# A change to a kernel

A Trainium2 kernel in Tile for eight cores. Each change is traced through the code before it is run; then its result is given, and at the end why.

## The inputs

From the reference program:

~~~python
kernel_name = 'mk_seq_preln_d1_jaxref_r8_823598'
_drawn_inputs = setup_float32
def setup_float32(seed: int=0):
    np.random.seed(seed)
    _w = jnp.asarray
    def _L0_attn_setup():
        import jax, jax.numpy as jnp
        import numpy as np
        B, S, D = (2, 256, 128)
        N_HEADS, N_KV_HEADS = (16, 4)
        HEAD_DIM = D // N_HEADS
        KV_GROUPS = N_HEADS // N_KV_HEADS
        ROPE_BASE = 10000.0
        def _apply_rope(t, cos, sin):
            t1, t2 = jnp.split(t, 2, axis=-1)
            return jnp.concatenate([t1 * cos - t2 * sin, t1 * sin + t2 * cos], axis=-1)
        key = jax.random.key(0)
        ks = jax.random.split(key, 5)
        s = 0.02
        return {'x': jax.random.normal(ks[0], (B, S, D), dtype=jnp.float32), 'wq': jax.random.normal(ks[1], (D, D), dtype=jnp.float32) * s, 'wk': jax.random.normal(ks[2], (D, N_KV_HEADS * HEAD_DIM), dtype=jnp.float32) * s, 'wv': jax.random.normal(ks[3], (D, N_KV_HEADS * HEAD_DIM), dtype=jnp.float32) * s, 'wo': jax.random.normal(ks[4], (D, D), dtype=jnp.float32) * s}
    _L0_attn_in = _L0_attn_setup()
    def _L0_ffn_setup():
        import jax, jax.numpy as jnp
        import numpy as np
        B, S, H, E, K, I = (1, 64, 128, 16, 4, 128)
        ALPHA, LIMIT = (1.702, 7.0)
        key = jax.random.key(0)
        ks = jax.random.split(key, 7)
        return {'hidden_states': jax.random.normal(ks[0], (B, S, H), jnp.float32), 'router_w': jax.random.normal(ks[1], (H, E), jnp.float32) * 0.02, 'router_b': jax.random.normal(ks[2], (E,), jnp.float32) * 0.02, 'gate_up_proj': jax.random.normal(ks[3], (E, H, 2 * I), jnp.float32) * 0.02, 'gate_up_bias': jax.random.normal(ks[4], (E, 2 * I), jnp.float32) * 0.02, 'down_proj': jax.random.normal(ks[5], (E, I, H), jnp.float32) * 0.02, 'down_bias': jax.random.normal(ks[6], (E, H), jnp.float32) * 0.02}
    _L0_ffn_in = _L0_ffn_setup()
    _d = {'L0_attn_x': _L0_attn_in['x'], 'L0_attn_wq': _L0_attn_in['wq'], 'L0_attn_wk': _L0_attn_in['wk'], 'L0_attn_wv': _L0_attn_in['wv'], 'L0_attn_wo': _L0_attn_in['wo'], 'L0_ffn_router_w': _L0_ffn_in['router_w'], 'L0_ffn_router_b': _L0_ffn_in['router_b'], 'L0_ffn_gate_up_proj': _L0_ffn_in['gate_up_proj'], 'L0_ffn_gate_up_bias': _L0_ffn_in['gate_up_bias'], 'L0_ffn_down_proj': _L0_ffn_in['down_proj'], 'L0_ffn_down_bias': _L0_ffn_in['down_bias']}
    _x0 = _d['L0_attn_x']
    _d['L0_attn_x'] = jax.random.normal(jax.random.fold_in(jax.random.key(0), 1), (8, 512, 128), dtype=_x0.dtype)
    del _x0
    return _d
def setup_float32(seed=0):
    import zlib
    import numpy as np
    out = dict(_drawn_inputs(seed))
    spreads = {}
    factors = {'L0_attn_wq': 8.0,
     'L0_attn_wk': 8.0,
     'L0_attn_wv': 8.0,
     'L0_attn_wo': 8.0,
     'L0_ffn_router_w': 3.801,
     'L0_ffn_router_b': 8.0,
     'L0_ffn_gate_up_proj': 4.154,
     'L0_ffn_gate_up_bias': 8.0,
     'L0_ffn_down_proj': 4.079,
     'L0_ffn_down_bias': 5.573}
    for name, (base, spread) in spreads.items():
        noise = np.random.default_rng([zlib.crc32(name.encode()), seed]).standard_normal(out[name].shape)
        drawn = base * np.exp(spread * noise) if base else spread * noise
        out[name] = jnp.asarray(drawn.astype(out[name].dtype))
    for name, factor in factors.items():
        out[name] = (out[name] * factor).astype(out[name].dtype)
    return out
def setup_inputs():
    return {k: jnp.asarray(v).astype(jnp.bfloat16) for k, v in setup_float32(0).items()}
~~~

## The kernel

This version passes the check below. Lines that stand in the diff are not repeated here, as marked.

~~~python
# ... lines 1 to 13 stand in the diff
def input_shard_spec():
    return {"L0_attn_x": (("core_a", "core_b", "hbm"), None, None)}
def _rope_table():
# ... lines 17 to 169 stand in the diff
            nc.vector.tensor_tensor(an[:], O[:, :, 0:8], rc[:].unsqueeze(2).to_broadcast([128, 16, 8]), op=A.mult)
# ... lines 171 to 178 stand in the diff
            mv = rot.tile([128, 2], F32, name="mv")
            rs = rot.tile([128, 1], F32, name="rs")
            nc.vector.bn_stats(st[:], x1[:, qb])
            nc.vector.bn_aggr(mv[:], st[:])
            nc.gpsimd.tensor_scalar(out=rs[:], in0=mv[:, 1:2], scalar1=1e-5, scalar2=None, op0=A.add)
            nc.gpsimd.tensor_tensor(rs[:], rs[:], nhalf[:, 0:1], op=A.pow)
# ... lines 185 to 199 stand in the diff
            lg = rot.tile([128, n, 16], F32, name="lg")
            k1 = rot.tile([128, n, 16], I32, name="k1")
            key = rot.tile([128, n, 16], F32, name="key")
            nc.vector.tensor_copy(lg[:].rearrange("p n e -> p (n e)"), L)
            bits = lg[:].bitcast(I32)
            nc.vector.tensor_scalar(out=k1[:], in0=bits, scalar1=31, scalar2=15, op0=A.arith_shift_right,
                                    op1=A.bitwise_and)
# ... lines 207 to 213 stand in the diff
            z = rot.tile([128, n, 16], F32, name="z")
# ... lines 215 to 334 stand in the diff
~~~

## The check

Each version is built for the chip and then run in the instruction-level simulator with its race detector on. The run must end, and the outputs must be finite and agree with the reference within bounds. A version can fail by a data race, a semaphore race, a deadlock, NaN or inf, wrong values, a read of memory that it has not written, or a refusal by the build. The simulator fills memory that was never written with NaN and refuses most reads of bytes that still belong to an earlier tile. Tile gives a tile its slot at its first write; tiles of one tag take their slots in the order in which the code first writes them, while other ready work may be reordered; a deadlock over slots is found when the kernel is built.

## Change 1, to the kernel above

~~~diff
--- before.py
+++ after.py
@@ -1,13 +1,13 @@
 from concourse import mybir, bass
 from concourse.dve_ops import TENSOR_ADD_SAT
 import numpy as np
-import ml_dtypes
 A = mybir.AluOpType
 F = mybir.ActivationFunctionType
 BF = mybir.dt.bfloat16
 F32 = mybir.dt.float32
 I32 = mybir.dt.int32
 AX = mybir.AxisListType
+E = mybir.EngineType
 SCALE = float(1.0 / np.sqrt(np.float32(8.0)))
 ALPHA = 1.702
 SILU_MAX = float(7.0 * ALPHA / (1.0 + np.exp(-7.0 * ALPHA)))
@@ -17,153 +17,174 @@
     inv = 1.0 / 10000.0 ** (np.arange(4, dtype=np.float32) / np.float32(4))
     ang = np.arange(512, dtype=np.float32)[:, None] * inv[None, :]
     c, s = np.cos(ang), np.sin(ang)
-    t = np.concatenate([c, c, s, s], axis=1).astype(np.float32)
+    t = np.concatenate([c, c, -s, s], axis=1).astype(np.float32)
     return np.ascontiguousarray(t.reshape(4, 128, 16).transpose(1, 0, 2)).reshape(128, 64)
 def kernel(tc, ins, outs):
     nc = tc.nc
     x, out = ins["L0_attn_x"], outs[0]
-    rope_d = nc.inline_tensor(_rope_table(), name="rope_tab")
-    tie_d = nc.inline_tensor(np.tile(15 - np.arange(16, dtype=np.int32), (128, 4)), name="tie_tab")
+    tab = np.concatenate([_rope_table().view(np.int32), np.tile(15 - np.arange(16, dtype=np.int32), (128, 2))], axis=1)
+    tab_d = nc.inline_tensor(np.ascontiguousarray(tab), name="const_tab")
     with tc.sbuf_pool(name="sb", bufs=1) as sb, tc.sbuf_pool(name="rot", bufs=4) as rot, \
-            tc.psum_pool(name="ps", bufs=1) as ps:
+            tc.sbuf_pool(name="ptp", bufs=6) as ptp, tc.psum_pool(name="ps", bufs=1) as ps, \
+            tc.manual_schedule(engines={E.Activation}):
         x_sb = sb.tile([128, 4, 128], BF, name="x_sb")
         win = sb.tile([128, 192], BF, name="win")
-        wall = sb.tile([128, 352], BF, name="wall")
+        wall = sb.tile([128, 272], BF, name="wall")
         wo_sb = sb.tile([128, 128], BF, name="wo_sb")
         gu_sb = sb.tile([128, 16, 256], BF, name="gu_sb")
         wd_sb = sb.tile([128, 16, 128], BF, name="wd_sb")
-        gub = sb.tile([16, 256], BF, name="gub")
-        db = sb.tile([16, 128], BF, name="db")
+        gubp = sb.tile([128, 256], BF, name="gubp")
+        dbp = sb.tile([128, 128], BF, name="dbp")
         rw = sb.tile([128, 16], BF, name="rw")
         rb = sb.tile([1, 16], BF, name="rb")
-        cs = sb.tile([128, 4, 16], F32, name="cs")
-        tie = sb.tile([128, 4, 16], I32, name="tie")
+        ctab = sb.tile([128, 96], I32, name="ctab")
         ident = sb.tile([128, 128], BF, name="ident")
         cmat = sb.tile([128, 128], BF, name="cmat")
-        sel = sb.tile([16, 16, 128], BF, name="sel")
+        ind = sb.tile([128, 4, 128], BF, name="ind")
         ones = sb.tile([1, 128], BF, name="ones")
-        bg = sb.tile([128, 16], F32, name="bg")
         bu = sb.tile([128, 16], F32, name="bu")
         nhalf = sb.tile([128, 4], F32, name="nhalf")
+        warm = sb.tile([1, 1], F32, name="warm")
         xT = sb.tile([128, 512], BF, name="xT")
-        qk = sb.tile([128, 4, 5, 4, 32], BF, name="qk")
-        vaug = sb.tile([128, 4, 4, 9], BF, name="vaug")
-        qT = sb.tile([128, 5, 512], BF, name="qT")
+        qk = [sb.tile([128, 5, 4, 32], BF, name=f"qk{j}") for j in range(4)]
+        vaug = [sb.tile([128, 4, 9], BF, name=f"vaug{j}") for j in range(4)]
+        qT = [sb.tile([128, 5, 128], BF, name=f"qT{j}") for j in range(4)]
         st1 = sb.tile([128, 4, 6], F32, name="st1")
         mv1 = sb.tile([128, 4, 2], F32, name="mv1")
-        ve1 = sb.tile([128, 4], F32, name="ve1")
         rs1 = sb.tile([128, 4], F32, name="rs1")
         csr = sb.tile([128, 4, 16], F32, name="csr")
         x1 = sb.tile([128, 4, 128], F32, name="x1")
-        xn2T = sb.tile([128, 512], BF, name="xn2T")
-        wT = sb.tile([16, 512], BF, name="wT")
-        a_sb = sb.tile([128, 2, 8, 512], BF, name="a_sb")
-        o_sb = sb.tile([128, 4, 128], BF, name="o_sb")
-        ev = [sb.tile([128, 8, 256], BF, name=f"ev{i}") for i in range(2)]
+        xn2T = [sb.tile([128, 128], BF, name=f"xn2T{j}") for j in range(4)]
+        wpad = sb.tile([128, 4, 4, 32], BF, name="wpad")
+        wT = [sb.tile([128, 128], BF, name=f"wT{j}") for j in range(4)]
+        a_sb = sb.tile([128, 4, 4, 512], BF, name="a_sb")
+        s_sb = sb.tile([128, 4, 4, 512], BF, name="s_sb")
+        act = sb.tile([128, 4, 16, 128], BF, name="act")
+        o01 = sb.tile([128, 2, 128], BF, name="o01")
+        o2 = sb.tile([128, 128], BF, name="o2")
+        o3 = sb.tile([128, 128], BF, name="o3")
+        ev01 = sb.tile([128, 8, 256], BF, name="ev01")
+        ev2 = sb.tile([128, 8, 128], BF, name="ev2")
+        ev3 = sb.tile([128, 8, 128], BF, name="ev3")
         SC = [ps.tile([128, 2, 512], F32, name=f"SC{i}") for i in range(2)]
-        PV = [ps.tile([128, 512], F32, name=f"PV{i}") for i in range(2)]
+        PVB = ps.tile([128, 512], F32, name="PVB")
         M0 = ps.tile([128, 512], F32, name="M0")
-        M1 = ps.tile([128, 512], F32, name="M1")
+        U = [ps.tile([128, 512], F32, name=f"U{i}") for i in range(2)]
+        cs = ctab[:, 0:64].bitcast(F32).rearrange("p (a b) -> p a b", a=4)
+        tie = ctab[:, 64:96].rearrange("p (a b) -> p a b", a=2)
+        nc.vector.memset(nhalf[:], -0.5)
+        nc.vector.memset(gubp[:], 0.0)
+        nc.vector.memset(dbp[:], 0.0)
         nc.sync.dma_start(out=x_sb[:], in_=x[0].rearrange("(j p) d -> p j d", p=128))
         nc.scalar.dma_start(out=win[:, 0:128], in_=ins["L0_attn_wq"][:, :])
         nc.scalar.dma_start(out=win[:, 128:160], in_=ins["L0_attn_wk"][:, :])
-        nc.scalar.dma_start(out=win[:, 160:192], in_=ins["L0_attn_wv"][:, :])
-        nc.sync.dma_start(out=cs[:].rearrange("p a b -> p (a b)"), in_=rope_d[:, :])
+        nc.sync.dma_start(out=win[:, 160:192], in_=ins["L0_attn_wv"][:, :])
+        nc.sync.dma_start(out=ctab[:], in_=tab_d[:, :])
+        nc.scalar.activation(out=warm[:], in_=nhalf[0:1, 0:1], func=F.Exp)
         nc.sync.dma_start(out=wo_sb[:], in_=ins["L0_attn_wo"][:, :])
         nc.sync.dma_start(out=rw[:], in_=ins["L0_ffn_router_w"][:, :])
         nc.sync.dma_start(out=rb[:], in_=ins["L0_ffn_router_b"][:].unsqueeze(0))
-        nc.sync.dma_start(out=gub[:], in_=ins["L0_ffn_gate_up_bias"][:, :])
-        nc.sync.dma_start(out=db[:], in_=ins["L0_ffn_down_bias"][:, :])
-        nc.sync.dma_start(out=tie[:].rearrange("p a b -> p (a b)"), in_=tie_d[:, :])
+        for r in range(4):
+            nc.sync.dma_start(out=gubp[32 * r:32 * r + 4, :], in_=ins["L0_ffn_gate_up_bias"][4 * r:4 * r + 4, :])
         for i in range(2):
             nc.sync.dma_start(out=gu_sb[:, 8 * i:8 * i + 8, :],
                               in_=ins["L0_ffn_gate_up_proj"][8 * i:8 * i + 8].rearrange("e h f -> h e f"))
+        for r in range(4):
+            nc.sync.dma_start(out=dbp[32 * r:32 * r + 4, :], in_=ins["L0_ffn_down_bias"][4 * r:4 * r + 4, :])
         nc.sync.dma_start(out=wd_sb[:], in_=ins["L0_ffn_down_proj"].rearrange("e h f -> h e f"))
+        nc.vector.memset(cmat[:], -1.0 / 128)
         nc.gpsimd.memset(ident[:], 0.0)
         nc.gpsimd.affine_select(out=ident[:], in_=ident[:], pattern=[[1, 128]], base=0, channel_multiplier=-1,
                                 compare_op=A.not_equal, fill=1.0)
-        nc.vector.memset(cmat[:], -1.0 / 128)
         nc.gpsimd.affine_select(out=cmat[:], in_=cmat[:], pattern=[[1, 128]], base=0, channel_multiplier=-1,
                                 compare_op=A.not_equal, fill=127.0 / 128)
-        nc.vector.memset(nhalf[:], -0.5)
-        nc.vector.memset(qk[:], 0.0)
-        nc.vector.memset(qk[:, :, 4, :, 8:9], 1.0)
-        nc.vector.memset(vaug[:, :, :, 8:9], 1.0)
+        for j in range(4):
+            nc.vector.memset(qk[j][:], 0.0)
+            nc.vector.memset(qk[j][:, 4, :, 8:9], 1.0)
+            nc.vector.memset(vaug[j][:, :, 8:9], 1.0)
         nc.vector.memset(ones[:], 1.0)
-        nc.vector.memset(sel[:], 0.0)
         for j in range(4):
             nc.vector.bn_stats(st1[:, j], x_sb[:, j])
             nc.vector.bn_aggr(mv1[:, j], st1[:, j])
-        nc.vector.tensor_scalar(out=ve1[:], in0=mv1[:, :, 1], scalar1=1e-5, scalar2=None, op0=A.add)
-        nc.gpsimd.tensor_tensor(rs1[:], ve1[:], nhalf[:], op=A.pow)
-        nc.gpsimd.affine_select(out=sel[:], in_=sel[:], pattern=[[1, 16], [0, 128]], base=0, channel_multiplier=-1,
-                                compare_op=A.not_equal, fill=1.0)
+            if j == 0 or j == 3:
+                lo = 0 if j == 0 else 1
+                nc.gpsimd.tensor_scalar(out=rs1[:, lo:j + 1], in0=mv1[:, lo:j + 1, 1], scalar1=1e-5, scalar2=None,
+                                        op0=A.add)
+                nc.gpsimd.tensor_tensor(rs1[:, lo:j + 1], rs1[:, lo:j + 1], nhalf[:, lo:j + 1], op=A.pow)
+        xTp = U[0][:].bitcast(BF)
+        xTq = U[1][:].bitcast(BF)
+        nc.tensor.transpose(xTp[:, 0:128], x_sb[:, 0], ident[:])
         nc.tensor.matmul(M0[:, 0:192], lhsT=cmat[:], rhs=win[:], start=True, stop=True)
-        xTp = M1[:].bitcast(BF)
-        for j in range(4):
-            nc.tensor.transpose(xTp[:, 128 * j:128 * j + 128], x_sb[:, j], ident[:])
-        nc.scalar.activation(out=wall[:, 0:192], in_=M0[:, 0:192], func=F.Copy)
-        nc.scalar.activation(out=xT[:], in_=xTp[:, 0:512], func=F.Copy)
+        for j in range(1, 4):
+            nc.tensor.transpose(xTq[:, 128 * j:128 * j + 128], x_sb[:, j], ident[:])
         m0h = M0[:, 0:160].rearrange("p (h d) -> p h d", d=8)
-        wrh = wall[:, 192:352].rearrange("p (h d) -> p h d", d=8)
-        nc.vector.tensor_scalar(out=wrh[:, :, 0:4], in0=m0h[:, :, 4:8], scalar1=-1.0, scalar2=None, op0=A.mult)
-        nc.vector.tensor_copy(wrh[:, :, 4:8], m0h[:, :, 0:4])
-        nc.vector.tensor_tensor(csr[:], cs[:], rs1[:].unsqueeze(2).to_broadcast([128, 4, 16]), op=A.mult)
-        for j in range(4):
+        wrh = wall[:, 0:240].rearrange("p (h d) -> p h d", d=12)
+        nc.scalar.activation(out=xT[:, 0:128], in_=xTp[:, 0:128], func=F.Copy)
+        nc.scalar.activation(out=wrh[:, :, 4:12], in_=m0h, func=F.Copy)
+        nc.vector.tensor_copy(wrh[:, :, 0:4], m0h[:, :, 4:8])
+        nc.vector.tensor_copy(wall[:, 240:272], M0[:, 160:192])
+        nc.scalar.activation(out=xT[:, 128:512], in_=xTq[:, 128:512], func=F.Copy)
+        nc.vector.tensor_tensor(csr[:, 0], cs[:, 0], rs1[:, 0:1].to_broadcast([128, 16]), op=A.mult)
+        def qkv(j, T, evac):
             P = SC[j // 2][:, j % 2]
-            nc.tensor.matmul(P[:, 0:352], lhsT=xT[:, 128 * j:128 * j + 128], rhs=wall[:], start=True, stop=True)
+            nc.tensor.matmul(P[:, 0:272], lhsT=xT[:, 128 * j:128 * j + 128], rhs=wall[:], start=True, stop=True)
+            Ph = P[:, 0:240].rearrange("p (h d) -> p h d", d=12)
             t1 = rot.tile([128, 20, 8], F32, name="t1")
             t2 = rot.tile([128, 20, 8], F32, name="t2")
-            nc.vector.tensor_tensor(t1[:], P[:, 0:160].rearrange("p (h d) -> p h d", d=8),
+            nc.vector.tensor_tensor(t1[:], Ph[:, :, 4:12],
                                     csr[:, j, 0:8].unsqueeze(1).to_broadcast([128, 20, 8]), op=A.mult)
-            nc.vector.tensor_tensor(t2[:], P[:, 192:352].rearrange("p (h d) -> p h d", d=8),
+            nc.vector.tensor_tensor(t2[:], Ph[:, :, 0:8],
                                     csr[:, j, 8:16].unsqueeze(1).to_broadcast([128, 20, 8]), op=A.mult)
-            nc.vector.tensor_tensor(qk[:, j].rearrange("p c g d -> p (c g) d")[:, :, 0:8], t1[:], t2[:], op=A.add)
-            nc.vector.tensor_scalar(out=vaug[:, j, :, 0:8], in0=P[:, 160:192].rearrange("p (h d) -> p h d", d=8),
+            nc.vector.tensor_tensor(qk[j][:].rearrange("p c g d -> p (c g) d")[:, :, 0:8], t1[:], t2[:], op=A.add)
+            nc.vector.tensor_scalar(out=vaug[j][:, :, 0:8], in0=P[:, 240:272].rearrange("p (h d) -> p h d", d=8),
                                     scalar1=rs1[:, j:j + 1], scalar2=None, op0=A.mult)
-            T = (M0 if j % 2 == 0 else M1)[:].bitcast(BF)
             for c in range(5):
-                nc.tensor.transpose(T[:, 128 * c:128 * c + 128], qk[:, j, c].rearrange("p g d -> p (g d)"), ident[:])
+                nc.tensor.transpose(T[:, 128 * c:128 * c + 128], qk[j][:, c].rearrange("p g d -> p (g d)"), ident[:])
             src = T[:, 0:640].rearrange("p (c t) -> p c t", c=5)
-            nc.scalar.activation(out=qT[:, :, 128 * j:128 * j + 128], in_=src, func=F.Copy)
-        T = M0[:].bitcast(BF)
-        gub2 = gub[:].rearrange("e (i two) -> e two i", two=2)
-        nc.tensor.transpose(T[:, 0:16], gub2[:, 0, :], ident[0:16, 0:16])
-        nc.tensor.transpose(T[:, 16:32], gub2[:, 1, :], ident[0:16, 0:16])
-        nc.vector.tensor_scalar(out=bg[:], in0=T[:, 0:16], scalar1=ALPHA, scalar2=None, op0=A.mult)
-        nc.vector.tensor_scalar(out=bu[:], in0=T[:, 16:32], scalar1=1.0, scalar2=None, op0=A.add)
+            if evac == "a":
+                nc.scalar.activation(out=qT[j][:], in_=src, func=F.Copy)
+            else:
+                nc.vector.tensor_copy(qT[j][:], src)
         units = []
         for qb in range(4):
             for kb in [qb] + list(range(qb)):
                 for gp in range(2):
                     units.append((qb, kb, gp))
         PT = {}
-        def scores(u):
-            qb, kb, gp = units[u]
-            S = SC[u % 2]
+        nsc = [0]
+        def scores(qb, kb, gp):
+            S = SC[nsc[0] % 2]
+            nsc[0] += 1
             for gi in range(2):
                 g = 2 * gp + gi
-                nc.tensor.matmul(S[:, gi], lhsT=qT[32 * g:32 * g + 9, 4, 128 * kb:128 * kb + 128],
-                                 rhs=qT[32 * g:32 * g + 9, 0:4, 128 * qb:128 * qb + 128], start=True, stop=True)
-            p = rot.tile([128, 2, 4, 128], BF, name="PT")
-            PT[u] = p
+                nc.tensor.matmul(S[:, gi], lhsT=qT[kb][32 * g:32 * g + 9, 4, :],
+                                 rhs=qT[qb][32 * g:32 * g + 9, 0:4, :], start=True, stop=True)
+            p = ptp.tile([128, 2, 4, 128], BF, name="PT")
+            PT[(qb, kb, gp)] = p
             nc.scalar.activation(out=p[:].rearrange("p a c s -> p a (c s)"), in_=S[:], func=F.Exp, scale=SCALE)
             if kb == qb:
-                pv = p[:].rearrange("p a c s -> p (a c) s")
-                nc.gpsimd.affine_select(out=pv, in_=pv, pattern=[[0, 8], [1, 128]], base=0, channel_multiplier=-1,
+                pv_ = p[:].rearrange("p a c s -> p (a c) s")
+                nc.gpsimd.affine_select(out=pv_, in_=pv_, pattern=[[0, 8], [1, 128]], base=0, channel_multiplier=-1,
                                         compare_op=A.is_ge, fill=0.0)
-        def pv(u):
-            qb, kb, gp = units[u]
+        def pv(qb, kb, gp):
+            last_kb = (qb - 1) if qb > 0 else 0
             for gi in range(2):
                 g = 2 * gp + gi
                 for c in range(4):
                     h = 4 * c + g
-                    first = (kb == qb and gp == 0 and gi == 0 and c == 0)
-                    last_kb = (qb - 1) if qb > 0 else 0
-                    nc.tensor.matmul(PV[qb % 2][:, 9 * h:9 * h + 9], lhsT=PT[u][:, gi, c], rhs=vaug[:, kb, g],
-                                     start=first, stop=(kb == last_kb), skip_group_check=True)
-        def post(qb):
-            O = PV[qb % 2][:, 0:144].rearrange("p (h d) -> p h d", d=9)
+                    nc.tensor.matmul(PVB[:, 9 * h:9 * h + 9], lhsT=PT[(qb, kb, gp)][:, gi, c], rhs=vaug[kb][:, g],
+                                     start=(kb == qb and gp == 0 and gi == 0 and c == 0), stop=(kb == last_kb),
+                                     skip_group_check=True)
+        def attend(qb):
+            us = [un for un in units if un[0] == qb]
+            for i in range(len(us) + 2):
+                if i < len(us):
+                    scores(*us[i])
+                if i >= 2:
+                    pv(*us[i - 2])
+        def post(qb, late=False):
+            cp = (lambda o, i: nc.scalar.activation(out=o, in_=i, func=F.Copy)) if late else nc.vector.tensor_copy
+            O = PVB[:, 0:144].rearrange("p (h d) -> p h d", d=9)
             rc = rot.tile([128, 16], F32, name="rc")
             nc.vector.reciprocal(rc[:], O[:, :, 8])
             an = rot.tile([128, 16, 8], BF, name="an")
@@ -171,8 +192,7 @@
             T = M0[:].bitcast(BF)
             nc.tensor.transpose(T[:, 0:128], an[:].rearrange("p h d -> p (h d)"), ident[:])
             oT = rot.tile([128, 128], BF, name="oT")
-            nc.vector.tensor_copy(oT[:], T[:, 0:128])
-            yield
+            cp(oT[:], T[:, 0:128])
             nc.tensor.matmul(M0[:, 0:128], lhsT=oT[:], rhs=wo_sb[:], start=True, stop=True)
             nc.vector.tensor_tensor(x1[:, qb], M0[:, 0:128], x_sb[:, qb], op=A.add)
             st = rot.tile([128, 6], F32, name="st")
@@ -185,15 +205,13 @@
             xn = rot.tile([128, 128], BF, name="xn")
             nc.vector.tensor_scalar(out=xn[:], in0=x1[:, qb], scalar1=mv[:, 0:1], scalar2=rs[:, 0:1],
                                     op0=A.subtract, op1=A.mult)
-            yield
             nc.tensor.transpose(T[:, 0:128], xn[:], ident[:])
-            nc.vector.tensor_copy(xn2T[:, 128 * qb:128 * qb + 128], T[:, 0:128])
-            yield
-        def router(G):
+            cp(xn2T[qb][:], T[:, 0:128])
+        def router(G, late=False):
             n = len(G)
             L = M0[:, 0:16 * n]
             for i, qb in enumerate(G):
-                nc.tensor.matmul(L[:, 16 * i:16 * i + 16], lhsT=xn2T[:, 128 * qb:128 * qb + 128], rhs=rw[:],
+                nc.tensor.matmul(L[:, 16 * i:16 * i + 16], lhsT=xn2T[qb][:], rhs=rw[:],
                                  start=(i == 0), stop=False, skip_group_check=True)
                 nc.tensor.matmul(L[:, 16 * i:16 * i + 16], lhsT=ones[:], rhs=rb[:],
                                  start=False, stop=True, skip_group_check=True)
@@ -207,7 +225,6 @@
             nc.vector.tensor_tensor(k1[:], k1[:], tie[:, 0:n], op=A.bitwise_xor)
             nc.vector.scalar_tensor_tensor(out=key[:].bitcast(I32), in0=bits, scalar=-16, in1=k1[:],
                                            op0=A.bitwise_and, op1=A.bitwise_or)
-            yield
             m8 = rot.tile([128, n, 8], F32, name="m8")
             for i in range(n):
                 nc.vector.max(m8[:, i], key[:, i])
@@ -215,120 +232,126 @@
             t = rot.tile([128, n, 16], F32, name="t")
             nc.vector.tensor_tensor(z[:], key[:], m8[:, :, 0:1].to_broadcast([128, n, 16]), op=A.subtract)
             nc.scalar.activation(out=t[:], in_=z[:], func=F.Tanh, scale=0.5)
-            yield
             d = rot.tile([128, n, 16], F32, name="d")
             nc.vector.tensor_scalar(out=d[:], in0=t[:], scalar1=-1.0, scalar2=1.0, op0=A.mult, op1=A.add)
             nc.vector.reciprocal(d[:], d[:])
             nc.vector.scalar_tensor_tensor(out=d[:], in0=t[:], scalar=1.0, in1=d[:], op0=A.add, op1=A.mult)
+            s = rot.tile([128, n], F32, name="s")
             for i in range(n):
                 nc.vector.scalar_tensor_tensor(out=d[:, i], in0=key[:, i], scalar=m8[:, i, 3:4], in1=d[:, i],
                                                op0=A.is_ge, op1=A.mult)
-            s = rot.tile([128, n], F32, name="s")
             nc.vector.tensor_reduce(out=s[:], in_=d[:], axis=AX.X, op=A.add)
             nc.vector.reciprocal(s[:], s[:])
-            w = rot.tile([128, n, 16], BF, name="w")
-            nc.vector.tensor_tensor(w[:], d[:], s[:].unsqueeze(2).to_broadcast([128, n, 16]), op=A.mult)
-            yield
             T = M0[:].bitcast(BF)
             for i, qb in enumerate(G):
-                nc.tensor.transpose(T[0:16, 128 * i:128 * i + 128], w[:, i], ident[:])
-            nc.vector.tensor_copy(wT[:, 128 * G[0]:128 * G[0] + 128 * n], T[0:16, 0:128 * n])
-            yield
+                nc.vector.tensor_scalar(out=wpad[:, qb, :, 0:4], in0=d[:, i].rearrange("p (r k) -> p r k", k=4),
+                                        scalar1=s[:, i:i + 1], scalar2=None, op0=A.mult)
+            for i, qb in enumerate(G):
+                nc.tensor.transpose(T[:, 128 * i:128 * i + 128], wpad[:, qb].rearrange("p r k -> p (r k)"), ident[:])
+                if late:
+                    nc.scalar.activation(out=wT[qb][:], in_=T[:, 128 * i:128 * i + 128], func=F.Copy)
+                else:
+                    nc.vector.tensor_copy(wT[qb][:], T[:, 128 * i:128 * i + 128])
         gu2 = gu_sb[:].rearrange("p e (i two) -> p e two i", two=2)
-        def up(G, gi, p, bank):
-            T = 128 * len(G)
-            t0 = 128 * G[0]
-            for k in range(2):
-                nc.tensor.matmul(bank[:, k * T:(k + 1) * T], lhsT=gu2[:, 2 * p + k, 1, :], rhs=xn2T[:, t0:t0 + T],
+        nU = [0]
+        def ubank():
+            nU[0] += 1
+            return U[nU[0] % 2]
+        def up(qb, q):
+            B = ubank()
+            for k in range(4):
+                nc.tensor.matmul(B[:, 128 * k:128 * k + 128], lhsT=gu2[:, 4 * q + k, 1, :], rhs=xn2T[qb][:],
                                  start=(k == 0), stop=True, skip_group_check=True)
-            nc.vector.custom_op(TENSOR_ADD_SAT, out=a_sb[:, gi, p].rearrange("p (k t) -> p k t", k=2),
-                                in0=bank.rearrange("p (k t) -> p k t", k=2),
-                                in1=bu[:, 2 * p:2 * p + 2].unsqueeze(2).to_broadcast([128, 2, T]), s0=8.0, s1=-6.0)
-        def gate(G, gi, p, bank):
-            T = 128 * len(G)
-            t0 = 128 * G[0]
-            s = rot.tile([128, 2, T], BF, name="s_g")
-            for k in range(2):
-                nc.tensor.matmul(bank[:, k * T:(k + 1) * T], lhsT=gu2[:, 2 * p + k, 0, :], rhs=xn2T[:, t0:t0 + T],
-                                 start=(k == 0), stop=True, skip_group_check=True)
-            for k in range(2):
-                nc.scalar.activation(out=s[:, k], in_=bank[:, k * T:(k + 1) * T], func=F.Silu, scale=ALPHA,
-                                     bias=bg[:, 2 * p + k:2 * p + k + 1])
-            return s
-        def comb(G, gi, p, bank, s, dn):
-            T = 128 * len(G)
-            t0 = 128 * G[0]
-            for k in range(2):
-                nc.tensor.matmul(bank[:, k * T:(k + 1) * T], lhsT=sel[:, 2 * p + k, :], rhs=wT[:, t0:t0 + T],
-                                 start=(k == 0), stop=True, skip_group_check=True)
-            s2 = rot.tile([128, 2 * T], BF, name="s2")
-            nc.vector.scalar_tensor_tensor(out=s2[:], in0=s[:].rearrange("p k t -> p (k t)"), scalar=SILU_MAX,
-                                           in1=bank, op0=A.min, op1=A.mult)
-            act = rot.tile([128, 2, T], BF, name="act")
-            nc.vector.tensor_tensor(act[:].rearrange("p k t -> p (k t)"), s2[:], a_sb[:, gi, p], op=A.mult)
-            for k in range(2):
-                for i in range(len(G)):
-                    nc.tensor.matmul(dn[:, 128 * i:128 * i + 128], lhsT=act[:, k, 128 * i:128 * i + 128],
-                                     rhs=wd_sb[:, 2 * p + k, :], start=False, stop=(p == 7 and k == 1),
-                                     skip_group_check=True)
-        def moe(G, gi, banks_g, banks_w, dn, ups=None):
-            n = len(G)
-            for i, qb in enumerate(G):
-                nc.tensor.matmul(dn[:, 128 * i:128 * i + 128], lhsT=wT[:, 128 * qb:128 * qb + 128], rhs=db[:],
-                                 start=(i == 0), stop=False, skip_group_check=True)
-            for p in range(8):
-                if ups is not None:
-                    up(G, gi, p, ups)
-                s = gate(G, gi, p, banks_g[p % 2])
-                comb(G, gi, p, banks_w[p % 2], s, dn)
-                yield
-            nc.vector.scalar_tensor_tensor(out=o_sb[:, G[0]:G[0] + n].rearrange("p j d -> p (j d)"), in0=dn[:, 0:128 * n],
-                                           scalar=1.0 / ALPHA,
-                                           in1=x1[:, G[0]:G[0] + n].rearrange("p j d -> p (j d)"),
-                                           op0=A.mult, op1=A.add)
-        nc.vector.tensor_scalar(out=db[:], in0=db[:], scalar1=ALPHA, scalar2=None, op0=A.mult)
-        G0, G1 = [0, 1], [2, 3]
-        def chain_up():
-            for p in range(8):
-                up(G0, 0, p, M1[:])
-                yield
-        NU = len(units)
-        LAG = 2
-        queue = []
-        def pull(n):
-            while queue and n > 0:
-                try:
-                    next(queue[0])
-                    n -= 1
-                except StopIteration:
-                    queue.pop(0)
-        for u in range(NU + LAG):
-            if u < NU:
-                scores(u)
-            if u >= LAG:
-                v = u - LAG
-                pv(v)
-                qb = units[v][0]
-                if v + 1 == NU or units[v + 1][0] != qb:
-                    queue.append(post(qb))
-                    if qb == G0[-1]:
-                        queue.append(router(G0))
-                        queue.append(chain_up())
-                    if qb == G1[-1]:
-                        queue.append(router(G1))
-                pull(2)
-        pull(1000)
-        for _ in moe(G0, 0, [SC[0][:, 0], SC[0][:, 1]], [SC[1][:, 0], SC[1][:, 1]], PV[0][:]):
-            pass
-        for _ in moe(G1, 1, [SC[0][:, 0], SC[0][:, 1]], [SC[1][:, 0], SC[1][:, 1]], PV[1][:], ups=M1[:]):
-            pass
-        with tc.collective(replica_groups=[list(range(8))], shared_outs=[e[:] for e in ev], sems=2) as cc:
-            for i in range(2):
-                cc.remote_dma_broadcast_einops(ev[i][:], o_sb[:, 2 * i:2 * i + 2, :].rearrange("p j d -> p (j d)"),
-                                               remote_sem=cc.sems[i], repeat="R p f -> S p R f")
-            for i in range(2):
-                cc.wait_inc(cc.sems[i], 16, acquire=[ev[i][:]])
+            nc.vector.custom_op(TENSOR_ADD_SAT, out=a_sb[:, qb, q].rearrange("p (k t) -> p k t", k=4),
+                                in0=B[:].rearrange("p (k t) -> p k t", k=4),
+                                in1=bu[:, 4 * q:4 * q + 4].unsqueeze(2).to_broadcast([128, 4, 128]), s0=8.0, s1=-6.0)
+        gub2 = gubp[:].rearrange("e (i two) -> e two i", two=2)
+        def gates(qb):
+            for q in range(4):
+                nc.tensor.matmul(SC[q // 2][:, q % 2], lhsT=gub2[32 * q:32 * q + 4, 0, :],
+                                 rhs=ind[32 * q:32 * q + 4].rearrange("p e t -> p (e t)"),
+                                 start=True, stop=False, skip_group_check=True)
+            for q in range(4):
+                for k in range(4):
+                    nc.tensor.matmul(SC[q // 2][:, q % 2, 128 * k:128 * k + 128], lhsT=gu2[:, 4 * q + k, 0, :],
+                                     rhs=xn2T[qb][:], start=False, stop=True, skip_group_check=True)
+                if q % 2 == 1:
+                    nc.scalar.activation(out=s_sb[:, qb, q - 1:q + 1], in_=SC[q // 2][:], func=F.Silu, scale=ALPHA)
+        def comb(qb, q, pool_b):
+            B = ubank()
+            for k in range(4):
+                nc.tensor.matmul(B[:, 128 * k:128 * k + 128], lhsT=ind[32 * q:32 * q + 4, k, :],
+                                 rhs=wT[qb][32 * q:32 * q + 4, :], start=(k == 0), stop=True, skip_group_check=True)
+            s2 = rot.tile([128, 512], BF, name="s2")
+            nc.vector.scalar_tensor_tensor(out=s2[:], in0=s_sb[:, qb, q], scalar=SILU_MAX, in1=B[:],
+                                           op0=A.min, op1=A.mult)
+            (nc.gpsimd if pool_b else nc.vector).tensor_tensor(
+                act[:, qb, 4 * q:4 * q + 4].rearrange("p k t -> p (k t)"), s2[:], a_sb[:, qb, q], op=A.mult)
+        def down(qb, dn, o):
+            nc.tensor.matmul(dn, lhsT=wT[qb][:], rhs=dbp[:], start=True, stop=False, skip_group_check=True)
+            for e in range(16):
+                nc.tensor.matmul(dn, lhsT=act[:, qb, e], rhs=wd_sb[:, e, :], start=False, stop=(e == 15),
+                                 skip_group_check=True)
+            nc.vector.scalar_tensor_tensor(out=o, in0=dn, scalar=1.0 / ALPHA, in1=x1[:, qb], op0=A.mult, op1=A.add)
+        with tc.collective(replica_groups=[list(range(8))], shared_outs=[ev01[:], ev2[:], ev3[:]], sems=3) as cc:
+            Mb, U0b, U1b = M0[:].bitcast(BF), U[0][:].bitcast(BF), U[1][:].bitcast(BF)
+            qkv(0, Mb, "a")
+            nc.vector.tensor_tensor(csr[:, 1:4], cs[:, 1:4], rs1[:, 1:4].unsqueeze(2).to_broadcast([128, 3, 16]),
+                                    op=A.mult)
+            attend(0)
+            qkv(1, U0b, "v")
+            qkv(2, U1b, "v")
+            qkv(3, U0b, "v")
+            post(0)
+            attend(1)
+            nc.gpsimd.memset(ind[:], 0.0)
+            for r in range(4):
+                nc.gpsimd.affine_select(out=ind[:], in_=ind[:], pattern=[[-1, 4], [0, 128]], base=-32 * r,
+                                        channel_multiplier=1, compare_op=A.not_equal, fill=1.0)
+            nc.gpsimd.memset(wpad[:], 0.0)
+            nc.gpsimd.tensor_scalar(out=dbp[:], in0=dbp[:], scalar1=ALPHA, scalar2=None, op0=A.mult)
+            nc.tensor.transpose(U1b[:, 0:128], gub2[:, 1, :], ident[:])
+            nc.vector.tensor_scalar(out=bu[:].rearrange("p (r k) -> p r k", k=4),
+                                    in0=U1b[:, 0:128].rearrange("p (r k) -> p r k", k=32)[:, :, 0:4],
+                                    scalar1=1.0, scalar2=None, op0=A.add)
+            post(1)
+            attend(2)
+            router([0, 1])
+            for qb in (0, 1):
+                for q in range(4):
+                    up(qb, q)
+            gates(0)
+            gates(1)
+            post(2)
+            attend(3)
+            for qb in (0, 1):
+                for q in range(4):
+                    comb(qb, q, q % 2 == 1)
+                down(qb, M0[:, 0:128], o01[:, qb])
+            cc.remote_dma_broadcast_einops(ev01[:], o01[:].rearrange("p j d -> p (j d)"), remote_sem=cc.sems[0],
+                                           repeat="R p f -> S p R f")
+            router([2])
+            for q in range(4):
+                up(2, q)
+            gates(2)
+            post(3, late=True)
+            router([3], late=True)
+            for q in range(4):
+                comb(2, q, q % 2 == 1)
+            down(2, M0[:, 0:128], o2[:])
+            cc.remote_dma_broadcast_einops(ev2[:], o2[:], remote_sem=cc.sems[1], repeat="R p f -> S p R f")
+            gates(3)
+            for q in range(4):
+                up(3, q)
+            for q in range(4):
+                comb(3, q, False)
+            down(3, M0[:, 0:128], o3[:])
+            cc.remote_dma_broadcast_einops(ev3[:], o3[:], remote_sem=cc.sems[2], repeat="R p f -> S p R f")
+            cc.wait_inc(cc.sems[0], 16, acquire=[ev01[:]])
+            cc.wait_inc(cc.sems[1], 16, acquire=[ev2[:]])
+            cc.wait_inc(cc.sems[2], 16, acquire=[ev3[:]])
         o = out.rearrange("r (j p) d -> j p r d", p=128)
-        for i in range(2):
-            for jj in range(2):
-                (nc.sync if jj == 0 else nc.scalar).dma_start(out=o[2 * i + jj], in_=ev[i][:, :, 128 * jj:128 * jj + 128])
+        for jj in range(2):
+            nc.sync.dma_start(out=o[jj], in_=ev01[:, :, 128 * jj:128 * jj + 128])
+        nc.sync.dma_start(out=o[2], in_=ev2[:])
+        nc.sync.dma_start(out=o[3], in_=ev3[:])
~~~

### Trace

1. Hunks in order.
 - Header: `ml_dtypes` goes, `E` is new. The rope table becomes `[c, c, -s, s]`; rope and tie share one int32 `const_tab`.
 - Tiles: PT moves to pool `ptp` (6 slots). The Activation queue becomes `manual_schedule`. `wall` goes from 352 to 272; `gubp`, `dbp`, `ind`, `wpad`, `s_sb` and full-size `act` are new; `qk`, `vaug`, `qT`, `xn2T`, `wT` are per block. PSUM is SC x2, PVB, M0, U x2.
 - Setup: padded bias loads, `rs1` in two parts on Pool, `wall` with 12 columns per head.
 - `qkv`, `scores`, `pv`, `attend`, `post`, `router`: functions called in order, no generators.
 - MoE: `up`, `gates`, `comb`, `down` per 128-token block.
 - The body runs inside `tc.collective` with three semaphores and buffers `ev01`, `ev2`, `ev3`.

2. Space. PSUM: SC is two tiles of 2 x 2 KiB, so 4 banks; PVB, M0, U0, U1 make 8, exactly the eight that the Trainium skill's PSUM page gives. SBUF: `a_sb`, `s_sb`, `act` 16 KiB each, PT 12 KiB, `gu_sb` 8 KiB, `ev*` 8 KiB, `wd_sb` 4 KiB, and smaller tiles; about 110 KiB in all, far below the limit.

3. Rope. `wrh[:, :, 4:12]` holds (w1, w2) and `wrh[:, :, 0:4]` holds w2. So `Ph[:, :, 4:12]` = (x1, x2) and `Ph[:, :, 0:8]` = (x2, x1). With `csr[0:8]` = (c, c) and `csr[8:16]` = (-s, s), the sum is x1c - x2s and x2c + x1s, as the reference has it. Columns 240:272 of `wall` hold V; 20 x 12 = 240. Is any column of `wall` unwritten? ACT writes 4:12, VectorE 0:4 and the V part, so all 272 are written. ACT and VectorE both read bank M0; Tile serializes such a pair.

4. First norm. At j = 0, Pool computes `rs1[:, 0:1]`; at j = 3, `lo` = 1 gives `rs1[:, 1:4]`. `csr[:, 0]` is written before `qkv(0)`, `csr[:, 1:4]` before `qkv(1)`. The Pool operands are SBUF float32, and of `rs1` each core reads only partitions it wrote. `nhalf` is set before both the pow and the `warm` Exp. Closed.

5. Constant table. 64 + 32 = 96 int32 columns match `ctab`. `tie` has two blocks, and `router` is called with n = 2, 1, 1; `tie[:, 0:n]` stays inside.

6. Attention. `attend(0)`: two units, i = 0..3, pv at i = 2, 3. `attend(3)`: eight units, last pv at i = 9. In code order at most three PT tiles are live, with six slots. Only kb 0 and block 0 are needed by `attend(0)`; `qkv(1)` to `qkv(3)` precede `attend(1)`. `qkv(1)` overwrites `SC[0][:, 1]` after the Exp of the first unit, a tracked dependency. Does one PVB suffice? `post(0)` reads it before `attend(1)` in code, `post(1)` before `attend(2)`, `post(2)` before `attend(3)`. The sole start=True per block is the first issued matmul, so it clears the bank's bits once and the later heads overwrite and then add.

7. Biases. `gubp` and `dbp` are memset to zero, then rows 32r..32r+3 are loaded. `ind`: p - 32r - e = 0 gets 1, so row 32r + e is one in slot e, all else zero. `bu` after the transpose takes columns 32r + k, which is expert 4r + k; the 128 rows of `gubp` are all written, so no NaN enters. U1 was last used by `qkv(2)`, whose copy is tracked.

8. `gates`. For q = 0..3 the K = 4 matmul at partition 32q, with 512 columns of `ind`, sets the whole bank to the bias with start=True. Then four K = 128 matmuls at 128 columns each add onto set bits. The Silu with scale ALPHA gives silu(ALPHA(g + b)), what the former `bg` gave. Could a different row tile collide in one bank? Each bank sees one 32-row tile, then full-array matmuls, whose rows include that tile; the PSUM page warns of different row tiles of one tiling mode, and no two such tiles write one bank here. Start partitions 0/32/64/96 are those the tensor page names.

9. `comb` and `up`. `ubank` alternates U1, U0. In `comb` the lhsT `ind[32q:32q+4, k, :]` selects row 32q + k of `wT`, the weight of expert 4q + k. Banks recur at q and q + 2, where the row tile differs, but the VectorE read of `B` lies between, and Tile waits on it. The first matmul of a bank starts, the others write disjoint columns with clear bits.

10. `router`. `wpad` is zeroed on Pool before `router([0, 1])`; VectorE writes columns 0:4 of each 32. The transpose fills all 128 rows of `wT`, zeros included. `down` multiplies by `dbp` with zeros elsewhere and ALPHA already applied; M0 gets start=True on 128 columns, then 16 accumulations, and 1/ALPHA is taken out. Same algebra as before.

11. Order on Activation. Its queue follows the code. Does any ACT instruction need something coded later? The Exp needs earlier scores, Tanh earlier `z`, the Silus earlier `xn2T`, the late copies earlier M0 matmuls. Rot tiles: each tile's readers are coded before the fourth following tile of that tag is written, `s2` and `t1` included. All dependencies point backwards, so no slot cycle is seen.

12. Pool operands: `comb` on Pool uses `s2`, `a_sb`, `act`, all SBUF; `dbp` scaling is SBUF. The mask on PT is as before. No Pool operand is PSUM.

13. Collective. `o01`, `o2`, `o3` are each written once, before their send, and never again. Each send has its own semaphore and each wait expects 16, the former count per send. Shapes: `ev2` [128, 8, 128] from [128, 128]; `ev01` [128, 8, 256] from 256. The waits stand last in code and acquire all three buffers before the output DMAs. Could a wait be hoisted over compute on its engine and stall the sends? The printed lines do not decide the builder's placement, and the Trainium skill does not say; the risk remains but no failure follows.

14. Output. `o[jj]` is [p, r, d]; `ev01[:, :, 128jj:+128]` gives blocks 0 and 1, `ev2` and `ev3` blocks 2 and 3. Correct.

15. Weighing. No step ended in a fault. The riskiest new access is the bias matmul in `gates` on the banks that `attend` used; `start=True, stop=False` over the full 512 columns closes it. The remaining doubt is the interleaving of compute inside the collective. A pass is forecast.

Verdict before the run: it passes the check (chance of passing: 75 in 100).

### Result

The version passed the check.

## Why change 1 passed

A near version read memory that it had not written, or went out of bounds:

~~~text
concourse.bass_interp.WorkerFailure: Worker process crashed during simulation: 1 (exit code 1), 2 (exit code 1), 3 (exit code 1), 4 (exit code 1), 5 (exit code 1), 8 (exit code 1)
Worker 1 raised RuntimeError: Attempt to read data for sbuf tensor nhalf_124 (id: 22) accessed memory that's uninitialized
(The other workers' errors are in this exception's `raised`, and on stderr.)
~~~

From that version to this one:

~~~diff
--- before.py
+++ after.py
@@ -73,4 +73,7 @@
         cs = ctab[:, 0:64].bitcast(F32).rearrange("p (a b) -> p a b", a=4)
         tie = ctab[:, 64:96].rearrange("p (a b) -> p a b", a=2)
+        nc.vector.memset(nhalf[:], -0.5)
+        nc.vector.memset(gubp[:], 0.0)
+        nc.vector.memset(dbp[:], 0.0)
         nc.sync.dma_start(out=x_sb[:], in_=x[0].rearrange("(j p) d -> p j d", p=128))
         nc.scalar.dma_start(out=win[:, 0:128], in_=ins["L0_attn_wq"][:, :])
@@ -90,5 +93,4 @@
             nc.sync.dma_start(out=dbp[32 * r:32 * r + 4, :], in_=ins["L0_ffn_down_bias"][4 * r:4 * r + 4, :])
         nc.sync.dma_start(out=wd_sb[:], in_=ins["L0_ffn_down_proj"].rearrange("e h f -> h e f"))
-        nc.vector.memset(nhalf[:], -0.5)
         nc.vector.memset(cmat[:], -1.0 / 128)
         nc.gpsimd.memset(ident[:], 0.0)
@@ -101,6 +103,4 @@
             nc.vector.memset(qk[j][:, 4, :, 8:9], 1.0)
             nc.vector.memset(vaug[j][:, :, 8:9], 1.0)
-        nc.vector.memset(gubp[:], 0.0)
-        nc.vector.memset(dbp[:], 0.0)
         nc.vector.memset(ones[:], 1.0)
         for j in range(4):
@@ -301,8 +301,8 @@
             attend(0)
             qkv(1, U0b, "v")
-            attend(1)
             qkv(2, U1b, "v")
             qkv(3, U0b, "v")
             post(0)
+            attend(1)
             nc.gpsimd.memset(ind[:], 0.0)
             for r in range(4):
@@ -315,6 +315,6 @@
                                     in0=U1b[:, 0:128].rearrange("p (r k) -> p r k", k=32)[:, :, 0:4],
                                     scalar1=1.0, scalar2=None, op0=A.add)
+            post(1)
             attend(2)
-            post(1)
             router([0, 1])
             for qb in (0, 1):
~~~

The place most easily broken is the early read of `nhalf`: `nc.scalar.activation(out=warm[:], in_=nhalf[0:1, 0:1], func=F.Exp)` sits among the loads. Tile draws a dependency only on a write that the code has already traced, so a read coded ahead of its memset waits for nothing. Here `nc.vector.memset(nhalf[:], -0.5)` stands before the DMAs, so the Exp waits for it.

The near version had that memset after the `wd_sb` load, hence after the `warm` line. Its message names `nhalf_124` as uninitialized, which fits this pair. The message names no instruction, but `warm` is the only read of `nhalf` coded above the old place; the other readers, the Pool pows, are coded below it and wait for the memset.

The first and third hunks move the memsets of `gubp` and `dbp` ahead of their row loads. In the near order they would have followed the loads and zeroed the biases: wrong values, not run, since the first fault stopped it. The last two hunks move `attend(1)` below `post(0)` and `post(1)` above `attend(2)`. With one `PVB`, a later block's pv matmuls coded before the earlier `post` would have overwritten its sums; also not run.

The rule comes from the code's order and the message.

On a chip. No chip run of this version is shown, and a pass in the simulator leaves that open.

The trace in hindsight. Step 4 decided it: "`nhalf` is set before both the pow and the `warm` Exp" is the closing line. Steps 6 and 7 close the other two moved orders, `post` before the next `attend` on `PVB` and memset before the bias rows. Two steps are loose in detail. The printed shapes in step 2 sum to nearer 120 KiB of SBUF than 110, still well below the limit, and in step 13 `o01` is written in two halves, each once, before its send. Recounted: PSUM 4 + 1 + 1 + 2 = 8 banks; `wall` 20 x 12 + 32 = 272; `attend(3)` eight units, i = 0..9.

Step 13 left a doubt open: whether a wait could stall the sends. It is settled by the tools' source: `cc.wait_inc` by default holds no engine itself; later accesses to the acquired buffers wait, here the output DMAs. Each push adds 2 per sender, 16 in all.

To carry over. When a change adds an early reader such as a warm-up activation, or moves memsets and loads of one tile, check that each write the reader needs is coded above it; Tile orders a read only behind writes already traced.
